# A change to a kernel

A Trainium2 kernel in raw Bass. Each change is traced through the code before it is run; then its result is given, and at the end why.

## The inputs

From the reference program:

~~~python
kernel_name = 'mk_adaln_d1_jaxref_r8_09cd5b'
_drawn_inputs = setup_inputs
def setup_inputs(seed: int=0):
    np.random.seed(seed)
    _w = jnp.asarray
    def _L0_attn_setup():
        import jax, jax.numpy as jnp
        import numpy as np
        D = 128
        key = jax.random.key(seed)
        ks = jax.random.split(key, 7)
        s = 1.0 / np.sqrt(D)
        return {'x': jax.random.normal(ks[0], (4, 256, D), dtype=jnp.float32), 'Wq': jax.random.uniform(ks[1], (D, D), jnp.float32, -s, s), 'bq': jax.random.uniform(ks[2], (D,), jnp.float32, -s, s), 'Wk': jax.random.uniform(ks[3], (D, D), jnp.float32, -s, s), 'bk': jax.random.uniform(ks[4], (D,), jnp.float32, -s, s), 'Wv': jax.random.uniform(ks[5], (D, D), jnp.float32, -s, s), 'bv': jax.random.uniform(ks[6], (D,), jnp.float32, -s, s)}
    _L0_attn_in = _L0_attn_setup()
    def _L0_ffn_setup():
        import jax, jax.numpy as jnp
        import numpy as np
        EMBED_DIM = 128
        HIDDEN_DIM = 512
        NUM_EXPERTS = 8
        TOP_K = 2
        key = jax.random.key(seed)
        ks = jax.random.split(key, 4)
        std1 = float(np.sqrt(2.0 / EMBED_DIM))
        std2 = float(np.sqrt(2.0 / HIDDEN_DIM))
        x = jax.random.normal(ks[0], (1, 256, EMBED_DIM), dtype=jnp.float32)
        w_router = jax.random.normal(ks[1], (EMBED_DIM, NUM_EXPERTS), dtype=jnp.float32) * 0.02
        w1 = jax.random.normal(ks[2], (NUM_EXPERTS, EMBED_DIM, HIDDEN_DIM), dtype=jnp.float32) * std1
        b1 = jnp.zeros((NUM_EXPERTS, HIDDEN_DIM), dtype=jnp.float32)
        w2 = jax.random.normal(ks[3], (NUM_EXPERTS, HIDDEN_DIM, EMBED_DIM), dtype=jnp.float32) * std2
        b2 = jnp.zeros((NUM_EXPERTS, EMBED_DIM), dtype=jnp.float32)
        return {'x': x, 'w_router': w_router, 'w1': w1, 'b1': b1, 'w2': w2, 'b2': b2}
    _L0_ffn_in = _L0_ffn_setup()
    _L0_c = _w((lambda *s: np.random.randn(*s).astype(np.float32) * 0.05)(4, 128))
    _L0_wmod = _w((lambda *s: np.random.randn(*s).astype(np.float32) * 0.05)(128, 6 * 128) * 128 ** (-0.5))
    _d = {'L0_attn_x': _L0_attn_in['x'], 'L0_attn_Wq': _L0_attn_in['Wq'], 'L0_attn_bq': _L0_attn_in['bq'], 'L0_attn_Wk': _L0_attn_in['Wk'], 'L0_attn_bk': _L0_attn_in['bk'], 'L0_attn_Wv': _L0_attn_in['Wv'], 'L0_attn_bv': _L0_attn_in['bv'], 'L0_ffn_w_router': _L0_ffn_in['w_router'], 'L0_ffn_w1': _L0_ffn_in['w1'], 'L0_ffn_b1': _L0_ffn_in['b1'], 'L0_ffn_w2': _L0_ffn_in['w2'], 'L0_ffn_b2': _L0_ffn_in['b2'], 'L0_c': _L0_c, 'L0_wmod': _L0_wmod}
    _x0 = _d['L0_attn_x']
    _d['L0_attn_x'] = jax.random.normal(jax.random.fold_in(jax.random.key(seed), 1), (4, 1024, 128), dtype=_x0.dtype)
    del _x0
    return _d
def setup_inputs(seed=0):
    import zlib
    import numpy as np
    out = dict(_drawn_inputs(seed))
    spreads = {'L0_ffn_b1': (0.0, 0.8), 'L0_ffn_b2': (0.0, 0.8)}
    factors = {'L0_attn_bq': 3.924, 'L0_attn_bk': 8.0, 'L0_attn_bv': 3.66}
    for name, (base, spread) in spreads.items():
        noise = np.random.default_rng([zlib.crc32(name.encode()), seed]).standard_normal(out[name].shape)
        drawn = base * np.exp(spread * noise) if base else spread * noise
        out[name] = jnp.asarray(drawn.astype(out[name].dtype))
    for name, factor in factors.items():
        out[name] = (out[name] * factor).astype(out[name].dtype)
    return out
~~~

## The kernel

This version passes the check below. Parts that the changes do not touch are left out, as marked.

~~~python
from contextlib import ExitStack
import concourse.bass as bass
from concourse import mybir
ALU = mybir.AluOpType
ACT = mybir.ActivationFunctionType
AX = mybir.AxisListType
F32 = mybir.dt.float32
F32R = mybir.dt.float32r
I32 = mybir.dt.int32
U32 = mybir.dt.uint32
P = 128
D = 128
B = 4
SEQ = 1024
TPB = SEQ // P
NT = B * TPB
GQ = 4
NG = NT // GQ
E = 8
HID = 512
HB = HID // P
TOPK = 2
HALVES = 2
HT = NT // HALVES
TILES = (HT * P * TOPK + E * (P - 1)) // P
ROW = D + 2
PAIRS = NT * P * TOPK
NSLOT = HALVES * TILES * P
EPS = 1e-5
THR = HT
ROUNDS_A = {0: ("P", 7), 2: ("G", 2), 3: ("P", 1), 4: ("P", 2), 5: ("P", 4), 6: ("P", 5), 7: ("P", 6)}
ROUNDS_B = {1: ("G", 1), 2: ("P", 0), 4: ("P", 3), 5: ("G", 1), 6: ("G", 2)}
G_STEP = {1: 9, 2: 10}
X1_STEP = 4
MODS = {(0, "a"): 0, (0, "b"): 1, (1, "a"): 2, (1, "b"): 3}
ROUTE0 = GQ * (NG // 2 - 1) + G_STEP[2]
MOVED = {(ROUTE0 + 1, "b"): ("R", 0, 0)}
TAIL = {NT + 1: (None, ("G", NG - 2, 1)), NT + 2: (("G", NG - 2, 2), None),
        NT + 3: (None, ("G", NG - 1, 1)), NT + 4: (None, ("G", NG - 1, 2))}
STEPS = NT + 6
NBUF = 6
YBUF = 16
YSEM = 4
YRUN = YBUF // YSEM
ALL_TILES = HALVES * TILES
CHUNK = 4
NCHUNK = NT // CHUNK
CHOICE_AFTER = {1: 1, NG // 2 - 1: 1, NG - 3: 1, NG - 2: 1, NG - 1: 1}
POOL_GROUPS = NG // 2
ROUTE1 = STEPS - NT - 2
SCATTERS = HT * TOPK
SCATTER0 = {ROUTE0 + 2 + n: m for n, m in enumerate((3, 3, 4, 4, 5, 5, 4, 4))}
SCATTER1 = ROUTE1 + 2
SCATTER1_TILES = TILES - 4 - SCATTER1
def rounds_of(i, where):
    if i > NT:
        return TAIL.get(i, (None, None))["ab".index(where)]
    if (i, where) in MOVED:
        return MOVED[i, where]
    if (i, where) in MODS:
        return ("M", MODS[i, where], 0)
    r = (ROUNDS_A if where == "a" else ROUNDS_B).get(i % TPB)
    if r is None:
        return None
    kind, n = r
    if kind == "P":
        b = i // TPB + (0 if n == 7 else 1)
        return ("P", b, n) if 1 <= b < B else None
    first = i - G_STEP[n]
    return ("G", first // GQ, n) if first >= 0 and first % GQ == 0 else None
def logits_step(g):
    return [i for i in range(STEPS) for w in "ab" if rounds_of(i, w) == ("G", g, 2)][0]
def ln1_of(i):
    if i == 0:
        return (1, 0)
    b, n = {3: (2, 0), 1: (1, 1)}.get(i % TPB, (B, 0))
    return (i // TPB + b, n) if i // TPB + b < B else None
def products_of(i):
    if i >= NT - 1:
        return {NT - 1: [NT - 4, NT - 3], NT: [NT - 2], NT + 1: [NT - 1]}.get(i, [])
    return [i - 3] if i >= 3 else []
def sums_of(i):
    if i >= NT:
        return {NT: [NT - 4, NT - 3], NT + 1: [NT - 2, NT - 1]}.get(i, [])
    return [i - X1_STEP] if i >= X1_STEP else []
def summed(i):
    last = max(sums_of(i), default=0)
    return last // GQ if last % GQ == GQ - 1 else None
def all_rounds():
    order = [("P", 0, n) for n in range(8)]
    for i in range(STEPS):
        order += [r for r in (rounds_of(i, "a"), rounds_of(i, "b")) if r]
    return order + [("R", 1, 0)]
def schedule():
    order = [("attend", i) for i in range(NT + 2)]
    order += [("tile", -2), ("tile", -1), ("attend", NT + 2), ("tile", 0), ("tile", 1), ("attend", NT + 3)]
    for i in range(NT + 4, STEPS):
        order += [("tile", i - NT - 2), ("attend", i)]
    for t in range(ROUTE1, ALL_TILES + 1):
        order.append(("tile", t))
        for stage in {0: (0,), 1: (1, 2), 2: (3,)}.get(t - ROUTE1, ()):
            order.append(("route", stage))
        n, rest = divmod((t - TILES - 15) * 2, 3)
        if rest < 2 and 0 <= n < HT:
            order.append(("weigh", (n, 1)))
        if rest < 2 and 1 <= n <= HT:
            order.append(("combine", (n - 1, 1)))
    for a in range(HT, NT, CHUNK):
        order += [("weigh", (a, CHUNK)), ("combine", (a, CHUNK))]
    return order
def build(nc, x, Wq, bq, Wk, bk, Wv, bv, w_router, w1, b1, w2, b2, c, wmod, out):
    NTH = {r: n for n, r in enumerate(all_rounds())}
    ORDER = schedule()
    with ExitStack() as ctx:
        def sb(name, shape, dt=F32):
            return ctx.enter_context(nc.sbuf_tensor(name, shape, dt))
        def sem(name):
            return ctx.enter_context(nc.semaphore(name))
        ps_s = ctx.enter_context(nc.psum_tensor("ps_s", [P, 2, SEQ], F32))
        ps_t = ctx.enter_context(nc.psum_tensor("ps_t", [P, TPB, P], F32))
        ps_o = ctx.enter_context(nc.psum_tensor("ps_o", [P, GQ * P], F32))
        ps_m = ctx.enter_context(nc.psum_tensor("ps_m", [P, GQ * P], F32))
        ident = sb("ident", [P, P])
        before = sb("before", [P, P])
# ... lines 125 to 150 left out
        h_f = sb("h_f", [P, 2, GQ * P])
        h_hi = sb("h_hi", [P, SEQ], F32R)
        h_lo = sb("h_lo", [P, SEQ], F32R)
# ... lines 154 to 172 left out
        r_exp = sb("r_exp", [P, GQ, E])
# ... lines 174 to 207 left out
        wvT = y_sb[:, B]
        h2T = y_sb[:, YBUF - GQ:].rearrange("p a b -> p (a b)")
        dst_f = sb("dst_f", [P, HALVES * TILES])
        dst_i = sb("dst_i", [P, YBUF, 1], I32)
        slots_dram = nc.dram_tensor("slots", (NSLOT, ROW), F32, kind="Internal").ap()
        y_dram = nc.dram_tensor("pairs", (PAIRS + NSLOT, D), F32, kind="Internal").ap()
        S = {n: sem(n) for n in (
            "ident_ready w_loaded x_loaded c_loaded qkv_bias_loaded router_loaded c_rep_ready wmod_loaded "
            "w1_loaded w2_loaded bias_loaded "
            "mod_mm mod_ready c_exp_ready c_silu_ready wT_mm wT_hi_ready wT_lo_ready "
            "var1_ready rstd1_ready var2_ready rstd2_ready z1_ready z2_ready dve_chain pool_chain "
            "m_filled m_freed h_hi_ready h_lo_ready qk_hi "
            "scores max_ready exp_ready turned copied pv_part o_taken sum_made h2_ready "
            "choice_sub choice_exp choice_made route_slots route_tiles blank_ready "
            "slots_blank scattered_0 scattered_1 x_in_0 x_in_1 x_in_2 x_in_3 x_in_4 x_in_5 "
            "xT_mm xT_ready hid_mm tile_weights gelu_ready "
            "y_mm y_ready dst_ready y_out_0 y_out_1 y_out_2 y_out_3 y_in_0 y_in_1 y_in_2 y_in_3 "
            "weighed gated combined out_done").split()}
        def s(name):
            return S[name]
        x_t = x.rearrange("b (t p) d -> p (b t) d", p=P)
        out_t = out.rearrange("b (t p) d -> p (b t) d", p=P)
        y_pairs = y_dram[0:PAIRS].rearrange("(t p k) d -> p t (k d)", p=P, k=TOPK)
        def ps_h(t):
            return ps_s[:, t % 2, 0:HID]
        def ps_x(t):
            return ps_s[:, t % 2, 512:512 + P]
        def ps_y(t):
            return ps_t[:, t % 2 * 4]
        def bank_of(r):
            kind, who, n = r
            if kind != "P" or who or n == 0:
                return ps_m[:]
            if n <= 4:
                return ps_s[:, (n - 1) // 2, (n - 1) % 2 * 512:(n - 1) % 2 * 512 + 512]
            return {5: ps_t[:, 4:8].rearrange("p a b -> p (a b)"), 6: ps_o[:],
                    7: ps_t[:, 0:4].rearrange("p a b -> p (a b)")}[n]
        def load_expert(eng, t):
            return eng.value_load(tile_i[0:1, t:t + 1], min_val=0, max_val=E - 1)
        block = ctx.enter_context(nc.Block())
        @block.sync
        def _(sp):
            for b in range(B):
                sp.dma_start(x_sb[:, b * TPB:(b + 1) * TPB], x_t[:, b * TPB:(b + 1) * TPB]).then_inc(s("x_loaded"), 16)
                if b == 0:
                    for h, w in enumerate((Wq, Wk, Wv)):
                        sp.dma_start(w_raw[:, h], w).then_inc(s("w_loaded"), 16)
                    sp.dma_start(wmod_sb, wmod.rearrange("k (j f) -> k j f", j=6)).then_inc(s("wmod_loaded"), 16)
                    sp.dma_start(b_cols[:, 0:1], bq.rearrange("(d o) -> d o", o=1)).then_inc(s("qkv_bias_loaded"), 16)
                    sp.dma_start(b_cols[:, 1:2], bk.rearrange("(d o) -> d o", o=1)).then_inc(s("qkv_bias_loaded"), 16)
                    sp.dma_start(bv_bc[:], bv.rearrange("(o d) -> o d", o=1).to_broadcast([P, D])).then_inc(s("qkv_bias_loaded"), 16)
                    sp.dma_start(wr_sb[:], w_router).then_inc(s("router_loaded"), 16)
                sp.wait_ge(s("x_loaded"), 16 * (b + 1))
            sp.dma_start(w2_sb[:], w2.rearrange("e (j p) d -> p e j d", p=P)).then_inc(s("w2_loaded"), 16)
            sp.wait_ge(s("blank_ready"), 1)
            sp.dma_start(slots_dram.rearrange("(p t) r -> p t r", p=P),
                         blank[:].rearrange("p (o r) -> p o r", o=1).to_broadcast([P, ALL_TILES, ROW])).then_inc(s("slots_blank"), 16)
            sp.dma_start(w1_sb[:], w1.rearrange("e k h -> k e h")).then_inc(s("w1_loaded"), 16)
            sp.dma_start(b2_bc[:], b2.rearrange("(o e) d -> o (e d)", o=1).to_broadcast([P, E * D])).then_inc(s("bias_loaded"), 16)
            sp.dma_start(b1_cols[:], b1.rearrange("e (j p) -> p (e j)", p=P), allow_slow_non_contiguous=True).then_inc(s("bias_loaded"), 16)
            def load_tile(t):
                if t % TILES == 0:
                    sp.wait_ge(s(f"scattered_{t // TILES}"), 16 * TOPK * HT)
                if t >= NBUF:
                    sp.wait_ge(s("xT_mm"), t - NBUF + 1)
                    sp.wait_ge(s("dst_ready"), t - NBUF + 1)
                sp.dma_start(xs[:, t % NBUF], slots_dram[t * P:(t + 1) * P]).then_inc(s(f"x_in_{t % NBUF}"), 16)
            def load_pairs(half):
                end = min(-(-(half + 1) * TILES // YRUN) * YRUN, ALL_TILES)
                for r in range(YSEM):
                    sp.wait_ge(s(f"y_out_{r}"), 16 * len([t for t in range(end) if t // YRUN % YSEM == r]))
                for n in range(4):
                    if half:
                        sp.wait_ge(s("combined"), CHUNK * (n + 1))
                    else:
                        sp.wait_ge(s("pv_part"), NT)
                    a = half * HT + n * CHUNK
                    sp.dma_start(yy[:, n], y_pairs[:, a:a + CHUNK]).then_inc(s(f"y_in_{n}"), 16)
            def store(n):
                sp.wait_ge(s("combined"), CHUNK * (n + 1) if n < NCHUNK // HALVES else HT + n + 1 - NCHUNK // HALVES)
                sp.dma_start(out_t[:, n * CHUNK:(n + 1) * CHUNK], x_sb[:, n * CHUNK:(n + 1) * CHUNK]).then_inc(s("out_done"), 16)
            for t in range(NBUF - 1):
                load_tile(t)
            for what, n in ORDER:
                if what == "tile" and 0 <= n < ALL_TILES - NBUF + 1:
                    load_tile(n + NBUF - 1)
                if what == "tile" and n == TILES + 12:
                    load_pairs(0)
# ... lines 296 to 298 left out
            for n in range(NCHUNK // HALVES, NCHUNK):
                store(n)
            sp.wait_ge(s("out_done"), 16 * NCHUNK)
        @block.gpsimd
        def _(pool):
            chain = [0]
            def link(ins):
                chain[0] += 1
                ins.then_inc(s("pool_chain"), 1)
                pool.wait_ge(s("pool_chain"), chain[0])
# ... lines 309 to 329 left out
            def power(rstd, var):
                return nc.gpsimd.tensor_tensor(rstd, var, mhalf[:], ALU.pow)
            def rstd1_of(b, n):
                pool.wait_ge(s("var1_ready"), 2 * b + n + 1)
                power(rstd1[:, n * GQ:(n + 1) * GQ], var1[:, n * GQ:(n + 1) * GQ]).then_inc(s("rstd1_ready"), 1)
            def rstd2_of(g):
                pool.wait_ge(s("var2_ready"), g + 1)
                power(rstd2[:], var2[:]).then_inc(s("rstd2_ready"), 1)
            def modulate(g):
                pool.wait_ge(s("z2_ready"), g + 1)
                rows = h2[:, g * GQ:(g + 1) * GQ, 0:D]
                b = g * GQ // TPB
                link(nc.gpsimd.tensor_tensor(rows, rows, mod_b[:, b, 2:3].to_broadcast([P, GQ, D]), ALU.mult))
                nc.gpsimd.tensor_tensor(rows, rows, mod_b[:, b, 1:2].to_broadcast([P, GQ, D]), ALU.add).then_inc(s("h2_ready"), 1)
            def h_low(b, n):
                k = 2 * b + n
                pool.wait_ge(s("h_hi_ready"), k + 1)
                nc.gpsimd.tensor_tensor(h_lo[:, n * 512:(n + 1) * 512], h_f[:, n], h_hi[:, n * 512:(n + 1) * 512].bitcast(F32),
                                        ALU.subtract).then_inc(s("h_lo_ready"), 1)
            def scatter(half, a, n):
                for m in range(a, min(a + n, SCATTERS)):
                    if m == 0:
                        pool.wait_ge(s("route_slots"), half + 1)
                        if half == 0:
                            pool.wait_ge(s("slots_blank"), 16)
                    t, k = divmod(m, TOPK)
                    nc.gpsimd.indirect_dma_start(
                        out=slots_dram, out_offset=bass.IndirectOffsetOnAxis(ap=slot_i[:, half, k, t:t + 1], axis=0),
                        in_=h2[:, half * HT + t], in_offset=None).then_inc(s(f"scattered_{half}"), 16)
            def attend(i):
                if i in SCATTER0:
                    scatter(0, sum(n for j, n in SCATTER0.items() if j < i), SCATTER0[i])
                if summed(i - 1) is not None and summed(i - 1) < POOL_GROUPS:
                    modulate(summed(i - 1))
                if ln1_of(i):
                    rstd1_of(*ln1_of(i))
                for where in "ab":
                    r = rounds_of(i, where)
                    if r and r[0] == "P" and r[2] < 2:
                        h_low(r[1], r[2])
                if summed(i) is not None:
                    rstd2_of(summed(i))
            def send(t):
                u = t % YBUF
                pool.wait_ge(s("y_ready"), t + 1)
                nc.gpsimd.indirect_dma_start(
                    out=y_dram, out_offset=bass.IndirectOffsetOnAxis(ap=dst_i[:, u, 0:1], axis=0),
                    in_=y_sb[:, u], in_offset=None).then_inc(s(f"y_out_{u // YRUN}"), 16)
            rstd1_of(0, 0)
            rstd1_of(0, 1)
            h_low(0, 0)
            h_low(0, 1)
            sent = 0
            for what, n in ORDER:
                if what == "attend":
                    attend(n)
                if what == "combine" and n[1] == CHUNK:
                    a = n[0]
                    pool.wait_ge(s("gated"), (a - HT) // CHUNK + 1)
                    yc = yy[:, a // CHUNK % 4]
                    nc.gpsimd.tensor_tensor(x_sb[:, a:a + CHUNK], x_sb[:, a:a + CHUNK], yc[:, :, 0:D], ALU.add).then_inc(s("combined"), 1)
                if what == "tile" and n >= 1:
                    if SCATTER1 <= n < SCATTER1 + SCATTER1_TILES:
                        a, z = ((n - SCATTER1 + m) * SCATTERS // SCATTER1_TILES for m in (0, 1))
                        scatter(1, a, z - a)
                        now = sent + (1 if (n - SCATTER1) % 5 in (0, 2, 4) else 0)
                    else:
                        now = min(sent + 2, n)
# ... lines 398 to 401 left out
        def _(act):
            act.dma_start(cT[:], c.rearrange("b k -> k b"), allow_slow_non_contiguous=True).then_inc(s("c_loaded"), 16)
            act.wait_ge(s("c_loaded"), 16)
            nc.scalar.activation(c_exp[:], cT[:], ACT.Exp, scale=-1.0).then_inc(s("c_exp_ready"), 1)
            act.wait_ge(s("wT_mm"), 1)
            nc.scalar.activation(wvT, ps_o[:, 2 * D:3 * D], ACT.Copy)
            nc.scalar.activation(wT_hi[:].rearrange("p a b -> p (a b)"), ps_o[:, 0:2 * D], ACT.Copy).then_inc(s("wT_hi_ready"), 1)
            def round_of(r):
                kind, who, n = r
                if kind == "P" and n < 2:
                    act.wait_ge(s("m_freed"), NTH[r] + 1)
                    if who >= 1:
                        act.wait_ge(s("m_filled"), NTH[("P", who - 1, 7)] + 1)
                    nc.scalar.activation(h_hi[:, n * 512:(n + 1) * 512], h_f[:, n], ACT.Copy).then_inc(s("h_hi_ready"), 1)
                if kind == "P" and 2 <= n < 6:
                    act.wait_ge(s("m_filled"), NTH[r] + 1)
                    if who == 0 and n == 2:
                        act.wait_ge(s("qkv_bias_loaded"), 48)
                    t_hi = (q_hi, k_hi)[(n - 2) // 2]
                    col = (n % 2) * 512
                    nc.scalar.activation(t_hi[:, who % 2, col:col + 512], bank_of(r), ACT.Identity,
                                         bias=b_cols[:, (n - 2) // 2:(n - 2) // 2 + 1]).then_inc(s("qk_hi"), 1)
                if kind == "M":
                    act.wait_ge(s("m_filled"), NTH[r] + 1)
                    nc.scalar.activation(mod_b[:, who].rearrange("p j f -> p (j f)"), ps_m[:], ACT.Copy).then_inc(s("m_freed"), 1)
                if kind == "G" and n == 1:
                    act.wait_ge(s("m_filled"), NTH[r] + 1)
                    nc.scalar.activation(h2T, ps_m[:], ACT.Copy).then_inc(s("m_freed"), 1)
            def attend(i):
                if rounds_of(i, "a"):
                    round_of(rounds_of(i, "a"))
                if i < NT:
                    act.wait_ge(s("max_ready"), i + 1)
                    if i >= 2:
                        act.wait_ge(s("turned"), i - 1)
                    nc.scalar.activation(probs[:, i % 2], ps_s[:, i % 2], ACT.Exp, bias=nmax[:, i:i + 1],
                                         accum_out=rsum[:, i:i + 1]).then_inc(s("exp_ready"), 1)
                if rounds_of(i, "b"):
                    round_of(rounds_of(i, "b"))
                if 1 <= i <= NT:
                    j = i - 1
                    act.wait_ge(s("turned"), j + 1)
                    if j // GQ >= 2 and j % GQ == 0:
                        act.wait_ge(s("pv_part"), 4 * (j // GQ - 1))
                    q = j % GQ
                    nc.scalar.activation(pT[:, j // GQ % 2, :, q * P:(q + 1) * P], ps_t[:], ACT.Copy).then_inc(s("copied"), 1)
                for where in "ab":
                    r = rounds_of(i, where)
                    if r and r[0] == "G" and r[2] == 2:
                        choice_exp(r[1])
            def choice_exp(g):
                act.wait_ge(s("choice_sub"), g + 1)
                nc.scalar.activation(r_exp[:], r_sub[:], ACT.Exp).then_inc(s("choice_exp"), 1)
            def tile(t):
                if 0 <= t < ALL_TILES:
                    act.wait_ge(s("tile_weights"), t + 1)
                    act.wait_ge(s("hid_mm"), t + 1)
                    if t >= 2:
                        act.wait_ge(s("y_mm"), t - 1)
                    for j in range(HB):
                        ins = nc.scalar.activation(gT[:, t % 2, j * P:(j + 1) * P], ps_h(t)[:, j * P:(j + 1) * P],
                                                   ACT.Gelu_apprx_tanh, bias=b1_t[:, t % 3, j:j + 1])
                    ins.then_inc(s("gelu_ready"), 1)
            def weigh(a, n):
                c = a // CHUNK
                if a % CHUNK == 0:
                    act.wait_ge(s(f"y_in_{c % 4}"), 16 * (c // 4 + 1))
                for t in range(a, a + n):
                    for k in range(TOPK):
                        y = yy[:, c % 4, t % CHUNK, k * D:(k + 1) * D]
                        if k == 0 or n == 1:
                            ins = nc.scalar.activation(y, y, ACT.Copy, scale=top_w[:, t, k:k + 1])
                ins.then_inc(s("weighed"), 1)
# ... lines 475 to 484 left out
        def _(dve):
            chain = [0]
            def link(ins):
                chain[0] += 1
                ins.then_inc(s("dve_chain"), 1)
                dve.wait_ge(s("dve_chain"), chain[0])
            def ln1_stats(b, n):
# ... lines 492 to 499 left out
                link(ins)
                nc.vector.tensor_scalar(var1[:, a:a + GQ], mv1[:, a:a + GQ, 1], EPS, None, ALU.add).then_inc(s("var1_ready"), 1)
            def ln1_rows(b, n):
                dve.wait_ge(s("rstd1_ready"), 2 * b + n + 1)
                for t in range(n * GQ, (n + 1) * GQ):
                    ins = nc.vector.tensor_scalar(h2[:, b * TPB + t, 0:D], x_sb[:, b * TPB + t], mv1[:, t, 0:1], rstd1[:, t:t + 1],
                                                  ALU.subtract, ALU.mult)
                ins.then_inc(s("z1_ready"), 1)
            def ln2_rows(g):
                dve.wait_ge(s("rstd2_ready"), g + 1)
                b = g * GQ // TPB
                rows = h2[:, g * GQ:(g + 1) * GQ, 0:D]
                for t in range(GQ):
                    ins = nc.vector.tensor_scalar(h2[:, g * GQ + t, 0:D], x_sb[:, g * GQ + t], mv2[:, g % 2, t, 0:1], rstd2[:, t:t + 1],
                                                  ALU.subtract, ALU.mult)
                if g < POOL_GROUPS:
                    ins.then_inc(s("z2_ready"), 1)
                    return
                link(ins)
                link(nc.vector.tensor_tensor(rows, rows, mod_b[:, b, 2:3].to_broadcast([P, GQ, D]), ALU.mult))
                nc.vector.tensor_tensor(rows, rows, mod_b[:, b, 1:2].to_broadcast([P, GQ, D]), ALU.add).then_inc(s("h2_ready"), 1)
            def clamp(g, sgn):
                link(nc.vector.tensor_scalar(sgn, g, 0.0, 2.0, ALU.is_ge, ALU.mult))
                link(nc.vector.scalar_tensor_tensor(g, g, -1.0, g, ALU.mult, ALU.max))
                link(nc.vector.tensor_scalar(g, g, 0.25, None, ALU.max))
                nc.vector.scalar_tensor_tensor(g, sgn, -1.0, g, ALU.add, ALU.mult).then_inc(s("mod_ready"), 1)
# ... lines 526 to 535 left out
            nc.vector.tensor_copy(mod_a[:, 0], m[:, 0])
            nc.vector.tensor_scalar(mod_a[:, 1], m[:, 1], 1.0, None, ALU.add).then_inc(s("mod_ready"), 1)
            dve.wait_ge(s("mod_ready"), 1)
            def round_of(r):
                kind, who, n = r
                if kind == "P" and n < 2:
                    dve.wait_ge(s("m_filled"), NTH[r] + 1)
                    if who >= 1:
                        dve.wait_ge(s("h_lo_ready"), 2 * who + n - 1)
                    nc.vector.tensor_scalar(h_f[:, n], bank_of(r), mod_a[:, 1, who:who + 1], mod_a[:, 0, who:who + 1],
                                            ALU.mult, ALU.add).then_inc(s("m_freed"), 1)
                if kind == "P" and 2 <= n < 6:
                    if who == 0 and n == 2:
                        dve.wait_ge(s("qkv_bias_loaded"), 48)
                    dve.wait_ge(s("qk_hi"), 4 * who + n - 1)
                    w = (n - 2) // 2
                    t_hi, t_lo = ((q_hi, q_lo), (k_hi, k_lo))[w]
                    col = (n % 2) * 512
                    nc.vector.scalar_tensor_tensor(t_lo[:, who % 2, col:col + 512], bank_of(r), b_cols[:, w:w + 1],
                                                   t_hi[:, who % 2, col:col + 512].bitcast(F32),
                                                   ALU.add, ALU.subtract).then_inc(s("m_freed"), 1)
                if kind == "P" and n >= 6:
                    dve.wait_ge(s("m_filled"), NTH[r] + 1)
                    a = (n - 6) * GQ
                    nc.vector.tensor_tensor(v_sb[:, who % 2, a:a + GQ], bank_of(r).rearrange("p (a b) -> p a b", a=GQ),
                                            bv_bc[:].rearrange("p (o d) -> p o d", o=1).to_broadcast([P, GQ, D]),
                                            ALU.add).then_inc(s("m_freed"), 1)
                if kind == "R":
                    dve.wait_ge(s("m_filled"), NTH[r] + 1)
                    m = ps_m[:, 0:2 * HT * E].rearrange("p (w t e) -> p w t e", w=2, e=E)
                    nc.vector.tensor_copy(pos[:], m[:, 0])
                    nc.vector.tensor_copy(totals[:], m[:, 1].rearrange("p t e -> p e t")).then_inc(s("m_freed"), 1)
                    dve.wait_ge(s("m_freed"), NTH[r] + 1)
                if kind == "G" and n == 2:
                    dve.wait_ge(s("m_filled"), NTH[r] + 1)
                    a = who * GQ
                    nc.vector.tensor_copy(logits[:, a:a + GQ], ps_m[:, 0:GQ * E].rearrange("p (t e) -> p t e", e=E)).then_inc(s("m_freed"), 1)
                    dve.wait_ge(s("m_freed"), NTH[r] + 1)
                    choose_begin(who)
            def take_output(tiles):
                for j in tiles:
                    if j == 0:
                        dve.wait_ge(s("exp_ready"), 2)
                        link(nc.vector.reciprocal(rinv[:, 0:2], rsum[:, 0:2]))
                    dve.wait_ge(s("pv_part"), tiles[-1] + 1)
                    t = j % GQ
                    nc.vector.scalar_tensor_tensor(o_gated[:, t], ps_o[:, t * P:(t + 1) * P], rinv[:, j:j + 1], mod_b[:, j // TPB, 0],
                                                   ALU.mult, ALU.mult).then_inc(s("o_taken"), 1)
            def residual(j):
                g, t = divmod(j, GQ)
                dve.wait_ge(s("o_taken"), j + 1)
                nc.vector.tensor_tensor(x_sb[:, j], x_sb[:, j], o_gated[:, t], ALU.add).then_inc(s("sum_made"), 1)
                if j + 2 < NT:
                    dve.wait_ge(s("exp_ready"), j + 3)
                    nc.vector.reciprocal(rinv[:, j + 2:j + 3], rsum[:, j + 2:j + 3])
                dve.wait_ge(s("sum_made"), j + 1)
                link(nc.vector.bn_stats(stats2[:, t], x_sb[:, j]))
                if t == 0 and g >= 2:
                    dve.wait_ge(s("h2_ready"), g - 1)
                ins = nc.vector.bn_aggr(mv2[:, g % 2, t], stats2[:, t])
                if t == GQ - 1:
                    link(ins)
                    nc.vector.tensor_scalar(var2[:], mv2[:, g % 2, :, 1], EPS, None, ALU.add).then_inc(s("var2_ready"), 1)
            def choose_begin(g):
                lg = logits[:, g * GQ:(g + 1) * GQ]
                link(nc.vector.tensor_reduce(r_max[:], lg, AX.X, ALU.max))
                nc.vector.tensor_tensor(r_sub[:], lg, r_max[:].rearrange("p (t o) -> p t o", o=1).to_broadcast([P, GQ, E]),
                                        ALU.subtract).then_inc(s("choice_sub"), 1)
            def choose_end(g):
                a, h = g * GQ, g * GQ % HT
                dve.wait_ge(s("choice_exp"), g + 1)
                link(nc.vector.tensor_reduce(r_sum[:], r_exp[:], AX.X, ALU.add))
                link(nc.vector.reciprocal(r_inv[:], r_sum[:]))
                link(nc.vector.tensor_tensor(r_prob[:], r_exp[:], r_inv[:].rearrange("p (t o) -> p t o", o=1).to_broadcast([P, GQ, E]),
                                             ALU.mult))
                for t in range(GQ):
                    ins = nc.vector.max(top_w[:, a + t], r_prob[:, t])
                link(ins)
                for t in range(GQ):
                    ins = nc.vector.max_index(top_i[:, t], top_w[:, a + t], r_prob[:, t])
                link(ins)
                f = top_f[:, h:h + GQ]
                link(nc.vector.tensor_copy(f, top_i[:, :, 0:TOPK]))
                nc.vector.tensor_copy(h2[:, a:a + GQ, D + 1], f[:, :, 1])
                for k in range(TOPK):
                    ins = nc.vector.tensor_tensor(hot[:, k, h:h + GQ], iota_e[:].rearrange("p (o e) -> p o e", o=1).to_broadcast([P, GQ, E]),
                                                  f[:, :, k:k + 1].to_broadcast([P, GQ, E]), ALU.is_equal)
                link(ins)
                nc.vector.tensor_tensor(hot2[:, h:h + GQ], hot[:, 0, h:h + GQ], hot[:, 1, h:h + GQ], ALU.add).then_inc(s("choice_made"), 1)
            def route(half, stage):
                if stage == 0:
                    link(nc.vector.tensor_tensor_scan(upto[:].rearrange("p e t -> p (e t)"), keep[:].rearrange("p e t -> p (e t)"),
                                                      totals[:].rearrange("p e t -> p (e t)"), 0.0, ALU.mult, ALU.add))
                    link(nc.vector.tensor_tensor(cmp_n[:], upto[:, :, HT - 1:HT].to_broadcast([P, E, THR]),
                                            thr[:].rearrange("p (o j) -> p o j", o=1).to_broadcast([P, E, THR]), ALU.is_gt))
                    link(nc.vector.tensor_tensor(upto[:], upto[:], totals[:], ALU.subtract))
                    link(nc.vector.tensor_reduce(n_tiles[:], cmp_n[:], AX.X, ALU.add))
                    link(nc.vector.tensor_tensor_scan(end_t[:], ones[:, 0:E], n_tiles[:], 0.0, ALU.mult, ALU.add))
                    link(nc.vector.tensor_tensor(base_e[:], end_t[:], n_tiles[:], ALU.subtract))
                if stage == 1:
                    link(nc.vector.tensor_scalar(base_e[:], base_e[:], float(P), float(half * TILES * P), ALU.mult, ALU.add))
                    link(nc.vector.tensor_tensor(pos[:], pos[:],
                                                 upto[:].rearrange("p e t -> p t e"), ALU.add))
                    link(nc.vector.tensor_tensor(pos[:], pos[:], base_e[:].rearrange("p (o e) -> p o e", o=1).to_broadcast([P, HT, E]), ALU.add))
                if stage == 2:
                    for k in range(TOPK):
                        ins = nc.vector.tensor_tensor(pos_k[:, k], pos[:], hot[:, k], ALU.mult)
                    link(ins)
                    link(nc.vector.tensor_reduce(slot_f[:], pos_k[:], AX.X, ALU.add))
                    nc.vector.tensor_copy(slot_i[:, half], slot_f[:]).then_inc(s("route_slots"), 1)
                if stage == 3:
                    link(nc.vector.tensor_tensor(cmp_t[:], iota_t[:].rearrange("p (t o) -> p t o", o=1).to_broadcast([P, TILES, E]),
                                                 end_t[:].rearrange("p (o e) -> p o e", o=1).to_broadcast([P, TILES, E]), ALU.is_ge))
                    te = tile_e[:, half * TILES:(half + 1) * TILES]
                    link(nc.vector.tensor_reduce(te, cmp_t[:], AX.X, ALU.add))
                    link(nc.vector.tensor_scalar(te, te, float(E - 1), None, ALU.min))
                    nc.vector.tensor_copy(tile_i[:, half * TILES:(half + 1) * TILES], te).then_inc(s("route_tiles"), 1)
                    dve.wait_ge(s("route_tiles"), half + 1)
            def choices(i):
                for g in range(NG):
                    if logits_step(g) + CHOICE_AFTER.get(g, 3) == i:
                        choose_end(g)
            late = range(ROUTE0 + 2, STEPS)
            def attend(i):
                if i < NT:
                    dve.wait_ge(s("scores"), i + 1)
                    nc.vector.tensor_reduce(nmax[:, i:i + 1], ps_s[:, i % 2], AX.X, ALU.max, negate=True).then_inc(s("max_ready"), 1)
                if i == ROUTE0 + 1:
                    choices(i)
                if rounds_of(i, "a"):
                    round_of(rounds_of(i, "a"))
                if i % TPB in (1, 2) and i // TPB + 1 < B:
                    ln1_rows(i // TPB + 1, i % TPB - 1)
                if i == 3:
                    dve.wait_ge(s("m_freed"), NTH["M", B - 1, 0] + 1)
                    clamp(mod_b[:, :, 0], sgn_b)
                    dve.wait_ge(s("mod_ready"), 2)
                if i > NT:
                    take_output(products_of(i))
                if summed(i - 1) is not None and i not in late:
                    ln2_rows(summed(i - 1))
                for j in sums_of(i):
                    residual(j)
                if ln1_of(i):
                    ln1_stats(*ln1_of(i))
                if i == NT - 1:
                    choices(i)
                if i <= NT:
                    take_output(products_of(i))
                if i == ROUTE0 + 2:
                    route(0, 2)
                if summed(i - 1) is not None and i in late:
                    ln2_rows(summed(i - 1))
                if rounds_of(i, "b"):
                    round_of(rounds_of(i, "b"))
                if i not in (ROUTE0 + 1, NT - 1):
                    choices(i)
                if i == 5:
                    nc.vector.tensor_scalar(mod_b[:, :, 2], mod_b[:, :, 2], 1.0, None, ALU.add)
                    clamp(mod_b[:, :, 3], sgn_b)
                    dve.wait_ge(s("mod_ready"), 3)
                for stage in {1: (0, 1), 3: (3,)}.get(i - ROUTE0, ()):
                    route(0, stage)
            expert = {}
            def tile(t):
                if t == -2:
                    dve.wait_ge(s("bias_loaded"), 32)
                    dve.wait_ge(s("w1_loaded"), 16)
                if t + 2 < ALL_TILES:
                    n = t + 2
# ... lines 706 to 732 left out
                if n == 1:
                    link(nc.vector.tensor_tensor(yc[:, :, 0:D], yc[:, :, 0:D], yc[:, :, D:2 * D], ALU.add))
                else:
                    for t in range(n):
                        ins = nc.vector.scalar_tensor_tensor(yc[:, t, 0:D], yc[:, t, D:2 * D], top_w[:, a + t, 1:2], yc[:, t, 0:D],
                                                             ALU.mult, ALU.add)
                    link(ins)
                    nc.vector.tensor_tensor(yc[:, :, 0:D], yc[:, :, 0:D], mod_b[:, a // TPB, 3:4].to_broadcast([P, n, D]),
                                            ALU.mult).then_inc(s("gated"), 1)
                    return
                link(nc.vector.tensor_tensor(yc[:, :, 0:D], yc[:, :, 0:D], mod_b[:, a // TPB, 3:4].to_broadcast([P, n, D]), ALU.mult))
                nc.vector.tensor_tensor(x_sb[:, a:a + n], x_sb[:, a:a + n], yc[:, :, 0:D], ALU.add).then_inc(s("combined"), 1)
            round_of(("P", 0, 0))
            round_of(("P", 0, 1))
            dve.wait_ge(s("wT_hi_ready"), 1)
            nc.vector.tensor_tensor(wT_lo[:].rearrange("p a b -> p (a b)"), ps_o[:, 0:2 * D],
                                    wT_hi[:].bitcast(F32).rearrange("p a b -> p (a b)"), ALU.subtract).then_inc(s("wT_lo_ready"), 1)
            dve.wait_ge(s("blank_ready"), 1)
            for b in range(B):
                ins = nc.vector.tensor_scalar(c_rep[:, b], ones[:], c_silu[:, b:b + 1], None, ALU.mult)
            ins.then_inc(s("c_rep_ready"), 1)
            for n in range(2, 8):
                round_of(("P", 0, n))
            for what, n in ORDER:
                if what == "attend":
                    attend(n)
                if what == "tile":
                    tile(n)
                if what == "route":
                    if n == 0:
                        round_of(("R", 1, 0))
                    route(1, n)
                if what == "combine":
                    combine(*n)
        @block.tensor
        def _(pe):
            def product3(o, l_hi, l_lo, r_hi, r_lo, first=True, last=True):
                nc.tensor.matmul(o, l_hi, r_hi, start=first, stop=False)
                nc.tensor.matmul(o, l_hi, r_lo, start=False, stop=False)
                return nc.tensor.matmul(o, l_lo, r_hi, start=False, stop=last)
# ... lines 773 to 781 left out
            ins.then_inc(s("mod_mm"), 1)
            def round_of(r):
                kind, who, n = r
                if NTH[r] >= 8:
                    pe.wait_ge(s("m_freed"), NTH[r])
                bank = bank_of(r)
                if kind == "P" and n < 2:
                    pe.wait_ge(s("z1_ready"), 2 * who + n + 1)
                    for t in range(GQ):
                        ins = nc.tensor.transpose(bank[:, t * P:(t + 1) * P], h2[:, who * TPB + n * GQ + t, 0:D], ident[:])
                if kind == "P" and 2 <= n < 6:
                    if n < 4:
                        pe.wait_ge(s("h_lo_ready"), 2 * who + n - 1)
                    if n == 2:
                        if who == 0:
                            pe.wait_ge(s("wT_lo_ready"), 1)
                            pe.wait_ge(s("mod_ready"), 1)
                    w, col = (n - 2) // 2, (n % 2) * 512
                    ins = product3(bank, wT_hi[:, w], wT_lo[:, w], h_hi[:, col:col + 512], h_lo[:, col:col + 512])
                if kind == "P" and n >= 6:
                    for t in range(GQ):
                        ins = nc.tensor.matmul(bank[:, t * P:(t + 1) * P], h_f[:, n - 6, t * P:(t + 1) * P], wvT, start=True, stop=True)
                if kind == "R":
                    pe.wait_ge(s("choice_made"), (who + 1) * NG // 2)
                    m = hot2[:].rearrange("p t e -> p (t e)")
                    nc.tensor.matmul(ps_m[:, 0:HT * E], before[:], m, start=True, stop=True)
                    ins = nc.tensor.matmul(ps_m[:, HT * E:2 * HT * E], ones[:], m, start=True, stop=True)
                if kind == "M":
                    if who == 0:
                        pe.wait_ge(s("c_rep_ready"), 1)
                    ins = nc.tensor.matmul(ps_m[:], c_rep[:, who], wmod_sb[:, 2:6].rearrange("p a b -> p (a b)"), start=True, stop=True)
                if kind == "G" and n == 1:
                    pe.wait_ge(s("h2_ready"), who + 1)
                    for t in range(GQ):
                        ins = nc.tensor.transpose(ps_m[:, t * P:(t + 1) * P], h2[:, who * GQ + t, 0:D], ident[:])
                if kind == "G" and n == 2:
                    if who == 0:
                        pe.wait_ge(s("router_loaded"), 16)
                    for t in range(GQ):
                        ins = nc.tensor.matmul(ps_m[:, t * E:(t + 1) * E], h2T[:, t * P:(t + 1) * P], wr_sb[:], start=True, stop=True)
                ins.then_inc(s("m_filled"), 1)
            def add_product(j):
                if j % TPB == 0:
                    pe.wait_ge(s("m_freed"), NTH[("P", j // TPB, 7)] + 1)
                if j >= 1:
                    pe.wait_ge(s("o_taken"), j - 1 if j == NT - 3 else j)
                pe.wait_ge(s("copied"), j + 1)
                q = slice(j % GQ * P, (j % GQ + 1) * P)
                for kb in range(TPB):
                    ins = nc.tensor.matmul(ps_o[:, q], pT[:, j // GQ % 2, kb, q], v_sb[:, j // TPB % 2, kb], start=(kb == 0), stop=(kb == TPB - 1))
                ins.then_inc(s("pv_part"), 1)
            def turn(j):
                if not 0 <= j < NT:
                    return
                pe.wait_ge(s("exp_ready"), j + 1)
                if j == 0:
                    pe.wait_ge(s("m_freed"), NTH[("P", 0, 7)] + 1)
                if j >= 1:
                    pe.wait_ge(s("copied"), j)
                for kb in range(TPB):
                    ins = nc.tensor.transpose(ps_t[:, kb], probs[:, j % 2, kb * P:(kb + 1) * P], ident[:])
                ins.then_inc(s("turned"), 1)
            def attend(i):
                if i < NT:
                    b = i // TPB
                    if i >= 2:
                        pe.wait_ge(s("exp_ready"), i - 1)
                    if i % TPB == 0:
                        pe.wait_ge(s("m_freed"), NTH[("P", b, 5)] + 1)
                    q = (i % TPB) * P
                    for half in range(2):
                        ins = product3(ps_s[:, i % 2, half * 512:(half + 1) * 512], q_hi[:, b % 2, q:q + P], q_lo[:, b % 2, q:q + P],
                                       k_hi[:, b % 2, half * 512:(half + 1) * 512], k_lo[:, b % 2, half * 512:(half + 1) * 512])
                    ins.then_inc(s("scores"), 1)
                if rounds_of(i, "a"):
                    round_of(rounds_of(i, "a"))
                if i >= NT - 1:
                    turn(i - 1)
                for j in products_of(i):
                    add_product(j)
                last = rounds_of(i, "b")
                if last and last[0] != "R":
                    round_of(last)
                if i < NT - 1:
                    turn(i - 1)
                if last and last[0] == "R":
                    round_of(last)
            expert = {}
            def tile(t):
                if t + 2 < ALL_TILES:
# ... lines 872 to 875 left out
                    elif t == -2:
                        pe.wait_ge(s("exp_ready"), NT)
                    nc.tensor.transpose(ps_x(n), xs[:, n % NBUF, 0:D], ident[:]).then_inc(s("xT_mm"), 1)
                if t == -1:
                    pe.wait_ge(s("route_tiles"), 1)
                    expert[0] = load_expert(pe, 0)
                if 0 <= t < ALL_TILES:
                    if t == 0:
                        pe.wait_ge(s("w2_loaded"), 16)
                        pe.wait_ge(s("copied"), NT)
                    pe.wait_ge(s("xT_ready"), t + 1)
                    if t >= 2:
# ... lines 888 to 916 left out
_INS = ['L0_attn_x', 'L0_attn_Wq', 'L0_attn_bq', 'L0_attn_Wk', 'L0_attn_bk', 'L0_attn_Wv', 'L0_attn_bv',
        'L0_ffn_w_router', 'L0_ffn_w1', 'L0_ffn_b1', 'L0_ffn_w2', 'L0_ffn_b2', 'L0_c', 'L0_wmod']
def kernel(**inputs):
# ... lines 920 to 925 left out
    for name in _INS:
        a = _np.ascontiguousarray(inputs[name])
        arrays[f"in_{name}_dram"] = a
        args.append(nc.dram_tensor(f"in_{name}_dram", a.shape, _mybir.dt.from_np(a.dtype), kind="ExternalInput").ap())
    args.append(nc.dram_tensor("out_dram", (B, SEQ, D), F32, kind="ExternalOutput").ap())
# ... lines 931 to 934 left out
~~~

## The check

Each version is built for the chip and then run in the instruction-level simulator with its race detector on. The run must end, and the outputs must be finite and agree with the reference within bounds. A version can fail by a data race, a semaphore race, a deadlock, NaN or inf, wrong values, a read of memory that it has not written, or a refusal by the build. The simulator fills memory that was never written with NaN and refuses most reads of bytes that still belong to an earlier tile.

## Change 1, to the kernel above

~~~diff
--- before.py
+++ after.py
@@ -32,7 +32,7 @@
 ROUNDS_B = {1: ("G", 1), 2: ("P", 0), 4: ("P", 3), 5: ("G", 1), 6: ("G", 2)}
 G_STEP = {1: 9, 2: 10}
 X1_STEP = 4
-MODS = {(0, "a"): 0, (0, "b"): 1, (1, "a"): 2, (1, "b"): 3}
+MODS = {(0, "a"): 0, (1, "a"): 1, (1, "b"): 2, (2, "a"): 3}
 ROUTE0 = GQ * (NG // 2 - 1) + G_STEP[2]
 MOVED = {(ROUTE0 + 1, "b"): ("R", 0, 0)}
 TAIL = {NT + 1: (None, ("G", NG - 2, 1)), NT + 2: (("G", NG - 2, 2), None),
@@ -45,7 +45,7 @@
 ALL_TILES = HALVES * TILES
 CHUNK = 4
 NCHUNK = NT // CHUNK
-CHOICE_AFTER = {1: 1, NG // 2 - 1: 1, NG - 3: 1, NG - 2: 1, NG - 1: 1}
+CHOICE_AFTER = {1: 1, NG // 2 - 1: 1, NG - 3: 1, NG - 2: 2, NG - 1: 1}
 POOL_GROUPS = NG // 2
 ROUTE1 = STEPS - NT - 2
 SCATTERS = HT * TOPK
@@ -73,7 +73,7 @@
 def ln1_of(i):
     if i == 0:
         return (1, 0)
-    b, n = {3: (2, 0), 1: (1, 1)}.get(i % TPB, (B, 0))
+    b, n = {7: (2, 0), 1: (1, 1)}.get(i % TPB, (B, 0))
     return (i // TPB + b, n) if i // TPB + b < B else None
 def products_of(i):
     if i >= NT - 1:
@@ -377,8 +377,6 @@
                     in_=y_sb[:, u], in_offset=None).then_inc(s(f"y_out_{u // YRUN}"), 16)
             rstd1_of(0, 0)
             rstd1_of(0, 1)
-            h_low(0, 0)
-            h_low(0, 1)
             sent = 0
             for what, n in ORDER:
                 if what == "attend":
@@ -742,11 +740,17 @@
                     return
                 link(nc.vector.tensor_tensor(yc[:, :, 0:D], yc[:, :, 0:D], mod_b[:, a // TPB, 3:4].to_broadcast([P, n, D]), ALU.mult))
                 nc.vector.tensor_tensor(x_sb[:, a:a + n], x_sb[:, a:a + n], yc[:, :, 0:D], ALU.add).then_inc(s("combined"), 1)
+            def h_low(n):
+                dve.wait_ge(s("h_hi_ready"), n + 1)
+                nc.vector.tensor_tensor(h_lo[:, n * 512:(n + 1) * 512], h_f[:, n], h_hi[:, n * 512:(n + 1) * 512].bitcast(F32),
+                                        ALU.subtract).then_inc(s("h_lo_ready"), 1)
             round_of(("P", 0, 0))
-            round_of(("P", 0, 1))
             dve.wait_ge(s("wT_hi_ready"), 1)
             nc.vector.tensor_tensor(wT_lo[:].rearrange("p a b -> p (a b)"), ps_o[:, 0:2 * D],
                                     wT_hi[:].bitcast(F32).rearrange("p a b -> p (a b)"), ALU.subtract).then_inc(s("wT_lo_ready"), 1)
+            round_of(("P", 0, 1))
+            h_low(0)
+            h_low(1)
             dve.wait_ge(s("blank_ready"), 1)
             for b in range(B):
                 ins = nc.vector.tensor_scalar(c_rep[:, b], ones[:], c_silu[:, b:b + 1], None, ALU.mult)
~~~

### Trace

1. The hunks, in order.
 - `MODS`: the four M rounds move from slots 0a, 0b, 1a, 1b to 0a, 1a, 1b, 2a. Touches `ps_m`, `mod_b`, `m_filled`, `m_freed`.
 - `CHOICE_AFTER[NG - 2]` goes from 1 to 2. Touches the step of `choose_end(6)`, with `r_exp`, `r_sub`, `r_prob` and `choice_made`.
 - `ln1_of`: key 3 becomes key 7, so `(2, 0)` statistics move from step 3 to 7 and `(3, 0)` from 11 to 15. Touches `mv1`, `var1`, `rstd1`.
 - Pool loses `h_low(0, 0)` and `h_low(0, 1)`, with their waits on `h_hi_ready`.
 - DVE gains `h_low(0)` and `h_low(1)`, and `round_of(("P", 0, 1))` moves behind `wT_lo`. Touches `h_f`, `h_hi`, `h_lo`, `h_lo_ready`.

2. Do the new M slots displace another round? Slot 2a has `ROUNDS_A[2] = ("G", 2)`, whose first is 2 - 10 < 0, so it was empty. Slot 1b was already an M slot. Slot 0b has no `ROUNDS_B` entry. The indices are M0=8, M1=9, M2=10, M3=11, then P(1,0)=12 at 2b and P(1,1)=13 at 3a. All numbers stay the same.

3. Can the shifted M rounds stall? PE fills M1 at step 1 after `m_freed` 9, which ACT gives at its 0a. M2 needs 10, which ACT gives at 1a, before its exp. M3 needs 11, given at ACT's 1b after exp(1); exp(1) needs only scores 1 and the maximum. ACT then waits `turned` 1, and PE reaches `turn(0)` right after filling M2. P(1,0) needs 12, from ACT's 2a, and `z1_ready` 3 from `ln1_rows(1, 0)` at DVE step 1. No cycle appears. DVE step 3 waits `m_freed` for `NTH["M", 3, 0] + 1` = 12 before `clamp`, and `take_output([0])` follows it, so the first use of `mod_b` is ordered.

4. Does the later `ln1_stats` still reach its consumers? Calls run (1,0) at 0, (1,1) at 1, (2,0) at 7, (2,1) at 9, (3,0) at 15, (3,1) at 17. `ln1_rows(2, 0)` runs at 9 and waits `rstd1_ready` 5, the fifth count, which Pool makes in its step 7. In DVE step 7 `residual(3)` raises `var2_ready`, then the statistics raise `var1_ready`; Pool waits for `var1` and then `var2`, and neither blocks the other. `ln2_rows(0)` comes at DVE step 8. `mv1` columns 0 to 3 were last read by `ln1_rows(1, 0)` at step 1. Part of `ln1_stats` is left out; its visible end shows no obstacle.

5. Are the moved `h_low` operands ready? ACT waits `m_freed` n+1 before reading `h_f[:, n]` and raises `h_hi_ready`; DVE waits `h_hi_ready` n+1, which covers both its own `h_f` write and ACT's `h_hi`. Both inputs are SBUF fp32 views, the output is the F32R type DVE already writes in `wT_lo`, and the function is defined before its call.

6. Can `h_lo_ready`, now raised by DVE and Pool, be met by the wrong increment? PE waits 1 for P(0,2) and 2 for P(0,3). Pool's first increment needs `h_hi_ready` 3, hence ACT's P(1,0), hence DVE's P(1,0), whose `m_filled` comes after PE passed both of those waits. DVE's two counts therefore land before Pool's. ACT's `m_filled` wait on P(0,7) also orders Pool's overwrite of `h_lo` behind PE's reads. Closed.

7. Does the moved `round_of(("P", 0, 1))` deadlock? It now sits behind `wT_hi_ready`, which ACT gives after its waits for `c_loaded` and `wT_mm`. PE's P(0,1) waits only `z1_ready`, and P(0,2) needs `h_lo_ready` 1 and `wT_lo_ready`, both produced by DVE without any wait on P(0,2). PE's opening and ACT's ending lines are left out; nothing printed closes a loop.

8. Now the choice delay. NG is 8, NT 32. `TAIL` puts ("G", 6, 2) at 34a and ("G", 7, 2) at 36b. Earlier groups: group 2 has logits at 18 and its end at 21, the next logits come at 22; group 4 has 26 and 29, before 30. With value 1, group 6 ended at 35. With value 2, `logits_step(g) + CHOICE_AFTER.get(g, 3) == i` gives 36. Group 7 ends at 37.

9. What is the order inside DVE step 36? `if rounds_of(i, "b"): round_of(rounds_of(i, "b"))` runs first and, for ("G", 7, 2), calls `choose_begin(7)`. Then `if i not in (ROUTE0 + 1, NT - 1): choices(i)` runs; ROUTE0 is 22, so the excluded steps are 23 and 31, and `choose_end(6)` follows `choose_begin(7)`. Is `r_exp` split by group? It is `sb("r_exp", [P, GQ, E])`, one buffer, and ACT writes all of it with `nc.scalar.activation(r_exp[:], r_sub[:], ACT.Exp)`.

10. Is there a wait that keeps ACT's group 7 write behind the group 6 reads? ACT at step 36 calls `choice_exp(7)`, whose only wait is `choice_sub` ≥ 8. DVE raises count 8 in `choose_begin(7)`, before `choose_end(6)` starts. DVE's `choose_end(6)` waits `choice_exp` ≥ 7, already met by ACT at step 34. It then reads `r_exp` in `tensor_reduce(r_sum...)` and again, two links later, in the `r_prob` multiply. ACT's step 36 has no other rounds or copies; its earlier program work cannot depend on `choice_made` 7. So nothing orders ACT's write of `r_exp` against those two reads. The overview page of the Trainium skill says engines run in parallel and unsynchronised access to one memory is a hazard.

11. Consequence of that overlap: group 6 may take its sum or probabilities from group 7's exponentials, finite but wrong routing and weights. The count for group 7 is unaffected and `choice_made` still reaches 8 before ("R", 1, 0), so no hang precedes it. `r_sub` itself is safe: `choice_exp(6)` had finished reading it well before, and `choose_end` never reads it.

12. Weighing: the M slots, the statistics shift and the DVE `h_low` hold up. The certain fault is the unordered ACT write and DVE reads of `r_exp` in step 36, present on every schedule for a detector that goes by ordering; wrong values depend on timing. The forecast is a data race.

Verdict before the run: it fails with a data race (chance of passing: 4 in 100).

### Result

The version failed with a data race.

~~~text
RaceCondition: Single-core race (core 0)
WRITE(r_exp) without proper synchronization with prior op READ(r_exp) which is DVE instruction #560, but this WRITE is only synchronized with DVE instructions through #559.
Prior Instruction I-2897 : DVE TensorReduce wait:S[choice_exp]>=7 out=[dt.float32@r_sum_set:[[4, 128], [1, 4]]] in=[dt.float32@r_exp_set:[[32, 128], [8, 4], [1, 8]]] op=AluOpType.add axis=AxisListType.X  update:S[dve_chain]++1
Current Instruction I-1225 : ACT Activation wait:S[choice_sub]>=8 out=[dt.float32@r_exp_set:[[32, 128], [1, 32]]] in=[dt.float32@r_sub_set:[[32, 128], [1, 32]], 0, 1, 0] func=ActivationFunctionType.Exp  update:S[choice_exp]++1
~~~

## Trying a fix

Step 10 of the trace found this: DVE #560 is `tensor_reduce(r_sum[:], r_exp[:]...)` of `choose_end(6)`, behind `choice_exp` ≥ 7; ACT's overwrite in `choice_exp(7)` waits only `choice_sub` ≥ 8. A wait for `choice_made` ≥ g supplies the missing order and keeps the delay.

~~~diff
--- before.py
+++ after.py
@@ -450,4 +450,6 @@
             def choice_exp(g):
                 act.wait_ge(s("choice_sub"), g + 1)
+                if g >= 1:
+                    act.wait_ge(s("choice_made"), g)
                 nc.scalar.activation(r_exp[:], r_sub[:], ACT.Exp).then_inc(s("choice_exp"), 1)
             def tile(t):
~~~

`choice_made` 7 comes from the end of `choose_end(6)`, behind linked `r_exp` reads, so ACT writes afterwards. A deadlock is the new risk, but `choose_end(6)` needs only `choice_exp` 7, given at step 34; earlier groups already end before the next begins. `r_sub` stays ordered: ACT frees ("G", 7, 1) after `choice_exp(6)`, PE waits for that, and DVE waits for PE. Left-out lines leave a small doubt. Chance of passing: 92 in 100.

The patched version passed the check.

The run confirms that ordering ACT's write behind the reads clears the race without a deadlock; the patched version was not run on a chip. It cures the fault and keeps all of the change. It gives up an overlap: `choice_made` is raised at the end of `choose_end(6)`, later than the last `r_exp` read. Running `choices(36)` ahead of round b on DVE, as for `ROUTE0 + 1`, is another place, not tried.

## Why change 1 failed

The rule comes from the message and the code: a write on another engine must be ordered, by its own wait or by a chain through other engines, after an increment that follows the last old read, and a count raised between two groups' work covers only what stands before it. Before the change `choose_end(6)` ran at step 35, so its linked reads finished before `choose_begin(7)` and `choice_sub` itself covered them.

A chip could be harmed (not run): the overview page of the Trainium skill calls unsynchronised concurrent access a real hazard, and group 6 could get group 7's exponentials.

The trace in hindsight. Steps 9 and 10 decided it, and both hold.

Step 11 called `r_sub` safe ("had finished reading it well before") without a line. The code closes it: `choose_begin(7)` waits for `m_filled` of `("G", 7, 2)`, which PE fills only after ACT's `m_freed` from `("G", 7, 1)` at 35b, behind `choice_exp(6)` on ACT. Steps 4 and 7 rested partly on left-out lines in `ln1_stats` and at the PE opening. The patched version keeps `MODS`, `ln1_of` and the DVE `h_low` as changed and passed, so under the check those parts hold together with the delay.

To carry over. When a delay table moves the consumer of a single buffer past the start of the next group, list the order inside the shared step and check that some wait ahead of the overwrite, directly or through another engine, counts an increment made after the last old read.
